# A start-up scatter-add per output slot on the GpSimd queue, with the `added` semaphore thresholds raised to match across GpSimd, Vector and Sync

A Trainium2 kernel in raw Bass, reviewed for correctness before it was run.

## The reference

~~~python
import numpy as np
import jax
import jax.numpy as jnp
def _softmax(x, axis=-1):
    return jax.nn.softmax(x, axis=axis)
def _gelu(x):
    return jax.nn.gelu(x, approximate=True)
def _silu(x):
    return jax.nn.silu(x)
def _sigmoid(x):
    return jax.nn.sigmoid(x)
def _layernorm(x, axis=-1, eps=1e-05):
    m = jnp.mean(x, axis=axis, keepdims=True)
    v = jnp.var(x, axis=axis, keepdims=True)
    return (x - m) / jnp.sqrt(v + eps)
def _scatter_add(tgt, idx, src, axis=0):
    return tgt.at[idx].add(src)
def _segment_sum(src, seg, n):
    return jax.ops.segment_sum(src, seg, n)
kernel_name = 'mk_lm_tower_d1_tok_ids768_r4_78cf5c'
def setup_inputs(seed: int=0):
    np.random.seed(seed)
    _w = jnp.asarray
    def _rec_inputs():
        import jax
        import jax.numpy as jnp
        _rk = jax.random.key(seed)
        x = jax.random.randint(jax.random.fold_in(_rk, 1), (8, 512), 0, 8000, jnp.int32)
        return x
    x = _rec_inputs()
    def _L0_tok_setup():
        import jax, jax.numpy as jnp
        import numpy as np
        N_QUBITS = 6
        N_LAYERS = 3
        DIM = 1 << N_QUBITS
        VOCAB = 8000
        EMBED = 192
        B, S = (16, 1024)
        def _cnot_perm(control, target):
            idx = np.arange(DIM)
            cbit = idx >> N_QUBITS - 1 - control & 1
            flipped = idx ^ 1 << N_QUBITS - 1 - target
            return np.where(cbit == 1, flipped, idx)
        _idx = np.arange(DIM)
        Z_SIGNS = np.stack([1.0 - 2.0 * (_idx >> N_QUBITS - 1 - q & 1) for q in range(N_QUBITS)], axis=1).astype(np.float32)
        def _apply_ry(state, theta, q):
            T = state.shape[0]
            left, right = (1 << q, 1 << N_QUBITS - 1 - q)
            s = state.reshape(T, left, 2, right)
            c = jnp.cos(theta * 0.5)[:, None, None]
            sn = jnp.sin(theta * 0.5)[:, None, None]
            a0, a1 = (s[:, :, 0, :], s[:, :, 1, :])
            out = jnp.stack([c * a0 - sn * a1, sn * a0 + c * a1], axis=2)
            return out.reshape(T, DIM)
        def _apply_rz(state, theta, q):
            T = state.shape[0]
            left, right = (1 << q, 1 << N_QUBITS - 1 - q)
            s = state.reshape(T, left, 2, right)
            ph = jnp.exp(1j * (theta * 0.5)).astype(state.dtype)[:, None, None]
            out = jnp.stack([jnp.conj(ph) * s[:, :, 0, :], ph * s[:, :, 1, :]], axis=2)
            return out.reshape(T, DIM)
        def _circuit_expvals(params):
            T = params.shape[0]
            state = jnp.zeros((T, DIM), dtype=jnp.complex64).at[:, 0].set(1.0)
            for layer in range(N_LAYERS):
                for q in range(N_QUBITS):
                    state = _apply_ry(state, params[:, layer, q, 0], q)
                    state = _apply_rz(state, params[:, layer, q, 1], q)
                if layer < N_LAYERS - 1:
                    for q in range(N_QUBITS - 1):
                        state = state[:, _cnot_perm(q, q + 1)]
                    if N_QUBITS > 2:
                        state = state[:, _cnot_perm(N_QUBITS - 1, 0)]
            probs = state.real ** 2 + state.imag ** 2
            return probs @ jnp.asarray(Z_SIGNS)
        key = jax.random.key(seed)
        k1, k2, k3, k4 = jax.random.split(key, 4)
        token_ids = jax.random.randint(k1, (B, S), 0, VOCAB)
        quantum_params = jax.random.normal(k2, (VOCAB, N_LAYERS, N_QUBITS, 2), dtype=jnp.float32) * 0.1
        post_w = jax.random.normal(k3, (EMBED, N_QUBITS), dtype=jnp.float32) / np.sqrt(N_QUBITS)
        post_b = jax.random.normal(k4, (EMBED,), dtype=jnp.float32) * 0.01
        return {'token_ids': token_ids, 'quantum_params': quantum_params, 'post_w': post_w, 'post_b': post_b}
    _L0_tok_all = _L0_tok_setup()
    _L0_tok_in = {k: v for k, v in _L0_tok_all.items() if k in ('quantum_params', 'post_w', 'post_b')}
    del _L0_tok_all
    def _L0_attn_setup():
        import math
        import jax, jax.numpy as jnp
        import numpy as np
        B, N, D_IN, D_OUT = (8, 512, 192, 192)
        key = jax.random.key(seed)
        k1, k2, k3 = jax.random.split(key, 3)
        x = jax.random.normal(k1, (B, N, D_IN), dtype=jnp.float32)
        W_qkv = jax.random.normal(k2, (D_IN, 3 * D_OUT), dtype=jnp.float32) * (1.0 / math.sqrt(D_IN))
        b_qkv = jax.random.normal(k3, (3 * D_OUT,), dtype=jnp.float32) * 0.02
        return {'x': x, 'W_qkv': W_qkv, 'b_qkv': b_qkv}
    _L0_attn_all = _L0_attn_setup()
    _L0_attn_in = {k: v for k, v in _L0_attn_all.items() if k in ('W_qkv', 'b_qkv')}
    del _L0_attn_all
    def _L0_ffn_setup():
        import jax, jax.numpy as jnp
        import numpy as np
        B, S, D, H, E, K = (1, 512, 192, 384, 8, 2)
        key = jax.random.key(seed)
        ks = jax.random.split(key, 6)
        scale_d = 1.0 / np.sqrt(D)
        scale_h = 1.0 / np.sqrt(H)
        return {'x': jax.random.normal(ks[0], (B, S, D), dtype=jnp.float32), 'Wg': jax.random.uniform(ks[1], (D, E), minval=-scale_d, maxval=scale_d, dtype=jnp.float32), 'W1': jax.random.uniform(ks[2], (E, D, H), minval=-scale_d, maxval=scale_d, dtype=jnp.float32), 'b1': jax.random.uniform(ks[3], (E, H), minval=-scale_d, maxval=scale_d, dtype=jnp.float32), 'W2': jax.random.uniform(ks[4], (E, H, D), minval=-scale_h, maxval=scale_h, dtype=jnp.float32), 'b2': jax.random.uniform(ks[5], (E, D), minval=-scale_h, maxval=scale_h, dtype=jnp.float32)}
    _L0_ffn_all = _L0_ffn_setup()
    _L0_ffn_in = {k: v for k, v in _L0_ffn_all.items() if k in ('Wg', 'W1', 'b1', 'W2', 'b2')}
    del _L0_ffn_all
    return {'x': x, 'L0_tok_quantum_params': _L0_tok_in['quantum_params'], 'L0_tok_post_w': _L0_tok_in['post_w'], 'L0_tok_post_b': _L0_tok_in['post_b'], 'L0_attn_W_qkv': _L0_attn_in['W_qkv'], 'L0_attn_b_qkv': _L0_attn_in['b_qkv'], 'L0_ffn_Wg': _L0_ffn_in['Wg'], 'L0_ffn_W1': _L0_ffn_in['W1'], 'L0_ffn_b1': _L0_ffn_in['b1'], 'L0_ffn_W2': _L0_ffn_in['W2'], 'L0_ffn_b2': _L0_ffn_in['b2']}
def reference(x, L0_tok_quantum_params, L0_tok_post_w, L0_tok_post_b, L0_attn_W_qkv, L0_attn_b_qkv, L0_ffn_Wg, L0_ffn_W1, L0_ffn_b1, L0_ffn_W2, L0_ffn_b2):
    import jax
    import jax.numpy as jnp
    def _L0_tok_ref(token_ids, quantum_params, post_w, post_b):
        import jax, jax.numpy as jnp
        import numpy as np
        N_QUBITS = 6
        N_LAYERS = 3
        DIM = 1 << N_QUBITS
        VOCAB = 8000
        EMBED = 192
        B, S = (16, 1024)
        def _cnot_perm(control, target):
            idx = np.arange(DIM)
            cbit = idx >> N_QUBITS - 1 - control & 1
            flipped = idx ^ 1 << N_QUBITS - 1 - target
            return np.where(cbit == 1, flipped, idx)
        _idx = np.arange(DIM)
        Z_SIGNS = np.stack([1.0 - 2.0 * (_idx >> N_QUBITS - 1 - q & 1) for q in range(N_QUBITS)], axis=1).astype(np.float32)
        def _apply_ry(state, theta, q):
            T = state.shape[0]
            left, right = (1 << q, 1 << N_QUBITS - 1 - q)
            s = state.reshape(T, left, 2, right)
            c = jnp.cos(theta * 0.5)[:, None, None]
            sn = jnp.sin(theta * 0.5)[:, None, None]
            a0, a1 = (s[:, :, 0, :], s[:, :, 1, :])
            out = jnp.stack([c * a0 - sn * a1, sn * a0 + c * a1], axis=2)
            return out.reshape(T, DIM)
        def _apply_rz(state, theta, q):
            T = state.shape[0]
            left, right = (1 << q, 1 << N_QUBITS - 1 - q)
            s = state.reshape(T, left, 2, right)
            ph = jnp.exp(1j * (theta * 0.5)).astype(state.dtype)[:, None, None]
            out = jnp.stack([jnp.conj(ph) * s[:, :, 0, :], ph * s[:, :, 1, :]], axis=2)
            return out.reshape(T, DIM)
        def _circuit_expvals(params):
            T = params.shape[0]
            state = jnp.zeros((T, DIM), dtype=jnp.complex64).at[:, 0].set(1.0)
            for layer in range(N_LAYERS):
                for q in range(N_QUBITS):
                    state = _apply_ry(state, params[:, layer, q, 0], q)
                    state = _apply_rz(state, params[:, layer, q, 1], q)
                if layer < N_LAYERS - 1:
                    for q in range(N_QUBITS - 1):
                        state = state[:, _cnot_perm(q, q + 1)]
                    if N_QUBITS > 2:
                        state = state[:, _cnot_perm(N_QUBITS - 1, 0)]
            probs = state.real ** 2 + state.imag ** 2
            return probs @ jnp.asarray(Z_SIGNS)
        b, s = token_ids.shape
        params = quantum_params[token_ids.reshape(-1)]
        ev = _circuit_expvals(params)
        emb = ev @ post_w.T + post_b
        return emb.reshape(b, s, -1)
    def _L0_attn_ref(x, W_qkv, b_qkv):
        import math
        import jax, jax.numpy as jnp
        import numpy as np
        B, N, D_IN, D_OUT = (8, 512, 192, 192)
        d_out = D_OUT
        qkv = jnp.einsum('bnd,de->bne', x, W_qkv) + b_qkv
        q = qkv[:, :, :d_out]
        k = qkv[:, :, d_out:2 * d_out]
        v = qkv[:, :, 2 * d_out:3 * d_out]
        scale = 1.0 / math.sqrt(d_out)
        scores = jnp.einsum('bqd,bkd->bqk', q, k) * scale
        attn = jax.nn.softmax(scores, axis=-1)
        context = jnp.einsum('bqk,bkd->bqd', attn, v)
        return context
    def _L0_ffn_ref(x, Wg, W1, b1, W2, b2):
        import jax, jax.numpy as jnp
        import numpy as np
        B, S, D, H, E, K = (1, 512, 192, 384, 8, 2)
        gate_scores = jnp.einsum('bsd,de->bse', x, Wg)
        topk_scores, topk_idx = jax.lax.top_k(gate_scores, K)
        topk_probs = jax.nn.softmax(topk_scores, axis=-1)
        h = jax.nn.gelu(jnp.einsum('bsd,edh->bseh', x, W1) + b1, approximate=False)
        y = jnp.einsum('bseh,eho->bseo', h, W2) + b2
        y_sel = jnp.take_along_axis(y, topk_idx[..., None], axis=2)
        return jnp.sum(topk_probs[..., None] * y_sel, axis=2)
    h = _L0_tok_ref(x, L0_tok_quantum_params, L0_tok_post_w, L0_tok_post_b)
    h = h + _L0_attn_ref(_layernorm(h, axis=-1), L0_attn_W_qkv, L0_attn_b_qkv)
    h = h + _L0_ffn_ref(_layernorm(h, axis=-1), L0_ffn_Wg, L0_ffn_W1, L0_ffn_b1, L0_ffn_W2, L0_ffn_b2)
    return h
_drawn_inputs = setup_inputs
def setup_inputs(seed=0):
    import zlib
    import numpy as np
    out = dict(_drawn_inputs(seed))
    spreads = {}
    factors = {'L0_tok_quantum_params': 3.93,
     'L0_tok_post_b': 5.867,
     'L0_attn_b_qkv': 3.886,
     'L0_ffn_b1': 7.289,
     'L0_ffn_b2': 3.471}
    for name, (base, spread) in spreads.items():
        noise = np.random.default_rng([zlib.crc32(name.encode()), seed]).standard_normal(out[name].shape)
        drawn = base * np.exp(spread * noise) if base else spread * noise
        out[name] = jnp.asarray(drawn.astype(out[name].dtype))
    for name, factor in factors.items():
        out[name] = (out[name] * factor).astype(out[name].dtype)
    return out
~~~

## The kernel before

This version passed the check below.

Parts that the change does not touch are left out, as marked.

~~~python
import itertools
import math
from contextlib import ExitStack
import numpy as np
import concourse.bass as bass
from concourse import mybir
ALU = mybir.AluOpType
ACT = mybir.ActivationFunctionType
AX = mybir.AxisListType
F32 = mybir.dt.float32
I32 = mybir.dt.int32
U32 = mybir.dt.uint32
BF16 = mybir.dt.bfloat16
QUBITS = 6
LAYERS = 3
ANGLES = LAYERS * QUBITS * 2
EPS = 1e-5
ROUNDER = 1.5 * 2.0 ** 23
TWO_PI_HIGH = 6.28125
TWO_PI_LOW = 2 * math.pi - TWO_PI_HIGH
PI_BELOW = 3.1415925
REDUCED = 10
TABLES_READY = 24
X_DONE = 52
CHAIN = 43
Z_SUPPORT = [list(range(1, QUBITS))] + [list(range(q + 1)) for q in range(1, QUBITS)]
X_SUPPORT = [[q, q + 1] for q in range(QUBITS - 1)] + [[QUBITS - 1, 0, 1]]
PAULI_CODE = {"I": 0, "Z": 1, "X": 2, "Y": 3}
# ... lines 29 to 83 left out
Z_STRINGS = at
PAIRS = QUBITS - 1
X_STRINGS = 9 * PAIRS + 27
# ... lines 87 to 99 left out
def build(nc, token_ids, angles, emb_w, qkv_w, gate_w, up_w, down_w, down_b, out):
    P = 128
    TOKENS = token_ids.shape[0] * token_ids.shape[1]
    BATCHES, SEQ = token_ids.shape
    D = qkv_w.shape[1] // 3
    D0, D1 = P, D - P
    K1 = D1 + 1
    TILES = SEQ // P
    T = TOKENS // P
    E = gate_w.shape[1]
    HID = up_w.shape[1] // E
    HC = HID // P
    SCALE = 1.0 / math.sqrt(D)
    REGION = TOKENS + P
    PAD_ROW = E * REGION
    WIDTH = D + 5
    NO_TOKEN = 1.0e6
    UNROLL = 4
    ROWS_KEPT = 3
    BLOCKS = -(-(2 * TOKENS // P + E - 1) // UNROLL) * UNROLL
    EV_STRIDE = P // TILES
    routed = nc.dram_tensor("routed", (PAD_ROW + P, WIDTH), F32, kind="Internal").ap()
# ... lines 122 to 125 left out
    with ctx:
        def sb(name, shape, dt=F32):
            return ctx.enter_context(nc.sbuf_tensor(name, shape, dt))
        def bank(name):
            return ctx.enter_context(nc.psum_tensor(name, [P, 512], F32))
        def sem(name):
            return ctx.enter_context(nc.semaphore(name))
# ... lines 133 to 237 left out
        skip = sb("skip", [P, E])
        ge = sb("ge", [P, E, BLOCKS])
        ge_w = sb("ge_w", [P, E - 1, BLOCKS])
        t_exp = sb("t_exp", [P, BLOCKS])
        t_row = sb("t_row", [P, BLOCKS])
        t_first = sb("t_first", [P, BLOCKS])
        t_i = sb("t_i", [P, 3, BLOCKS], I32)
        xb = sb("xb", [P, UNROLL, WIDTH])
        xbt0 = sb("xbt0", [P, P])
# ... lines 247 to 250 left out
        share_w = sb("share_w", [P, UNROLL, 2])
        dest = sb("dest", [P, UNROLL], I32)
        y_raw = sb("y_raw", [P, 2, D])
        y = sb("y", [P, UNROLL, D])
# ... lines 255 to 320 left out
        y_done = sem("y_done")
        added = [sem(f"added{i}") for i in range(UNROLL)]
        passed = sem("passed")
        def hold(eng):
# ... lines 325 to 327 left out
        def _(sp):
            sp.dma_start(ids[:, :, :], ids_view).then_inc(ids_in, 16)
            sp.dma_start(wqkv0[:, :], qkv_w[0:P, :]).then_inc(small_in, 16)
            sp.dma_start(wqkv1[:, :], qkv_w[P:D + 1, :]).then_inc(small_in, 16)
            sp.dma_start(wz[:, :, :], emb_w.rearrange("p (j d) -> p j d", j=TILES)).then_inc(small_in, 16)
            sp.dma_start(wg0[:, :], gate_w[0:P, :]).then_inc(small_in, 16)
            sp.dma_start(wg1[:, :], gate_w[P:D, :]).then_inc(small_in, 16)
            sp.dma_start(up0[:, :], up_w[0:P, :]).then_inc(up_in, 16)
            sp.dma_start(up1[:, :], up_w[P:D + 1, :]).then_inc(up_in, 16)
            sp.wait_ge(const_done, 1)
            sp.dma_start(routed[PAD_ROW:PAD_ROW + P, :], pad_rows[:, :]).then_inc(pads_out, 16)
            sp.wait_ge(ev_done, 1)
            sp.dma_start(down, down_w).then_inc(down_in, 16)
            sp.dma_start(down_bias, down_b.partition_broadcast(P)).then_inc(down_in, 16)
            with sp.Fori(0, BATCHES) as b:
                sp.wait_ge(h2_done, b * TILES + TILES)
                sp.dma_start(out_view[bass.ds(b, 1)].rearrange("o p f -> (o p) f"),
                             hres[:, bass.ds(b * TILES, TILES), :].rearrange("p j d -> p (j d)")).then_inc(h2_out, 16)
            sp.wait_ge(count_copied, 2)
            for e in range(E):
                rows = sp.value_load(count_i[0:1, e:e + 1], min_val=0, max_val=TOKENS)
                sp.dma_start(routed[bass.ds(rows + e * REGION, P), :], pad_rows[:, :]).then_inc(pads_out, 16)
            sp.wait_ge(pads_out, 16 * E + 16)
            sp.wait_ge(scattered, 16 * 2 * T)
            sp.wait_ge(table_done, 1)
            for n in range(UNROLL):
                row = sp.value_load(t_i[0:1, 1, n:n + 1], min_val=0, max_val=PAD_ROW)
                sp.dma_start(xb[:, n, :], routed[bass.ds(row, P), :]).then_inc(block_in[n], 16)
            with sp.Fori(0, BLOCKS // UNROLL - 1) as it:
                for n in range(UNROLL):
                    row = sp.value_load(t_i[0:1, 1, bass.ds((it + 1) * UNROLL + n, 1)], min_val=0, max_val=PAD_ROW)
                    sp.wait_ge(xbt_done, it * UNROLL + n + 1)
                    sp.wait_ge(share_done, (it * UNROLL + n) * 2 + 2)
                    sp.dma_start(xb[:, n, :], routed[bass.ds(row, P), :]).then_inc(block_in[n], 16)
            sp.wait_ge(h2_out, 16 * BATCHES)
            for n in range(UNROLL):
                sp.wait_ge(added[n], 16 * (BLOCKS // UNROLL))
        @block.gpsimd
        def _(pool):
            steps = [0]
            def step(instruction):
                steps[0] += 1
                instruction.then_inc(pool_step, 1)
            def join():
                pool.wait_ge(pool_step, steps[0])
            step(pool.memset(pad_rows[:, :], 0.0))
            join()
            pool.memset(pad_rows[:, WIDTH - 1:WIDTH], NO_TOKEN).then_inc(const_done, 1)
            pool.wait_ge(ids_in, 16)
            for t in range(T):
                b, j = divmod(t, TILES)
                pool.indirect_dma_start(out=theta[:, t, :], out_offset=None, in_=angles,
                                        in_offset=bass.IndirectOffsetOnAxis(ids[:, b, j:j + 1], 0)
                                        ).then_inc(angles_in, 16)
            step(pool.memset(ident[:, :], 0.0))
            step(pool.memset(ones[:, :], 1.0))
            step(pool.memset(minus_half[:, :], -0.5))
            step(pool.memset(ones_b[:, :], 1.0))
            step(pool.memset(so_far[:, :], 0.0))
            step(pool.iota(tok_i[:, :], [[SEQ, BATCHES], [1, TILES]], base=0, channel_multiplier=TILES))
            step(pool.iota(blk_i[:, :], [[1, BLOCKS]], base=0, channel_multiplier=0))
            step(pool.iota(exp_i[:, :], [[1, E]], base=0, channel_multiplier=0))
            join()
            step(pool.affine_select(out=ident[:, :], in_=ident[:, :], compare_op=ALU.not_equal, fill=1.0, base=0,
                                    pattern=[[-1, P]], channel_multiplier=1))
            step(pool.affine_select(out=before_f[:, :], in_=ones[:, :], compare_op=ALU.is_gt, fill=0.0, base=0,
                                    pattern=[[1, P]], channel_multiplier=-1))
            step(pool.tensor_copy(tok[:, :], tok_i[:, :]))
            step(pool.tensor_copy(blk[:, :], blk_i[:, :]))
            step(pool.tensor_copy(exp_f[:, :], exp_i[:, :]))
            join()
            step(pool.tensor_copy(before[:, :], before_f[:, :]))
            step(pool.tensor_scalar(region_f[:, :], exp_f[:, :], float(REGION), None, ALU.mult))
            join()
            pool.tensor_copy(exp_f[:, :], exp_i[:, :]).then_inc(const_done, 1)
# ... lines 403 to 422 left out
            by3 = x_str[:, :, :].rearrange("p (a b) t -> p a b t", b=3)
            xstep(pool.tensor_tensor(x_sum[:, :, :], by3[:, :, 0], by3[:, :, 1], ALU.add))
            xjoin()
            xstep(pool.tensor_tensor(x_sum[:, :, :], x_sum[:, :, :], by3[:, :, 2], ALU.add))
            xjoin()
            xstep(pool.tensor_tensor(x_sum[:, 0:3 * PAIRS], x_sum[:, 0:3 * PAIRS],
                                     rzy[:, 0:PAIRS].rearrange("p q a t -> p (q a) t"), ALU.mult))
            triple2 = x_sum[:, 3 * PAIRS:].rearrange("p (a b) t -> p a b t", b=3)
            xstep(pool.tensor_tensor(triple2, triple2, rzy[:, 0].unsqueeze(1).to_broadcast([P, 3, 3, T]), ALU.mult))
            xjoin()
            sum_by3 = x_sum[:, :, :].rearrange("p (a b) t -> p a b t", b=3)
            xstep(pool.tensor_tensor(x_sum2[:, :, :], sum_by3[:, :, 0], sum_by3[:, :, 1], ALU.add))
            xjoin()
            xstep(pool.tensor_tensor(x_sum2[:, :, :], x_sum2[:, :, :], sum_by3[:, :, 2], ALU.add))
            xjoin()
            xstep(pool.tensor_copy(x_exp[:, 0:PAIRS], x_sum2[:, 0:PAIRS]))
            xstep(pool.tensor_tensor(x_sum2[:, PAIRS:], x_sum2[:, PAIRS:], rzy[:, PAIRS], ALU.mult))
            xjoin()
            xstep(pool.tensor_tensor(x_exp[:, PAIRS], x_sum2[:, PAIRS], x_sum2[:, PAIRS + 1], ALU.add))
            xjoin()
            xstep(pool.tensor_tensor(x_exp[:, PAIRS], x_exp[:, PAIRS], x_sum2[:, PAIRS + 2], ALU.add))
            assert xsteps[0] == X_DONE, xsteps
            def copy_ev(b):
                if not (isinstance(b, int) and b == 0):
                    pool.wait_ge(evt_done, b)
                pool.tensor_copy(ev_b[:, :], ev[:, bass.ds(b * TILES, TILES), :].rearrange("p j e -> p (j e)")
                                 ).then_inc(ev_copied, 1)
            def rstd1(b):
                pool.wait_ge(var1_done, b + 1)
                pool.tensor_tensor(rs1[:, :], ve1[:, :], minus_half[:, :], ALU.pow).then_inc(rs1_done, 1)
            def rstd2(b, s):
                pool.wait_ge(var2_done, b * TILES + s + 1)
                pool.tensor_tensor(rs2[:, s % 2:s % 2 + 1], ve2[:, s % 2:s % 2 + 1], minus_half[:, 0:1], ALU.pow
                                   ).then_inc(rs2_done, 1)
            def scatter(b, kept):
                pool.wait_ge(slot_done, b + 1)
                hold(pool)
                for j in range(TILES):
                    for k in range(2):
                        pool.indirect_dma_start(out=routed, out_offset=bass.IndirectOffsetOnAxis(
                            slot[:, kept, k, j:j + 1], 0), in_=x2[:, kept, j, :], in_offset=None).then_inc(scattered, 16)
                pool.wait_ge(scattered, (b + 1) * (16 * 2 * TILES))
                pool.sem_inc(rows_free, 1)
            pool.sem_inc(rows_free, ROWS_KEPT - 1)
            pool.wait_ge(ev_done, 1)
            copy_ev(0)
            rstd1(0)
            def batch(b, kept, first=False, last=False):
                if not last:
                    copy_ev(b + 1)
                rstd2(b, 0)
                if not last:
                    rstd1(b + 1)
                rstd2(b, 1)
                rstd2(b, 2)
                rstd2(b, 3)
                if not first:
                    scatter(b - 1, (kept - 1) % ROWS_KEPT)
            batch(0, 0, first=True)
            with pool.Fori(0, (BATCHES - 2) // ROWS_KEPT) as i:
                for k in range(ROWS_KEPT):
                    batch(ROWS_KEPT * i + k + 1, (k + 1) % ROWS_KEPT)
            batch(BATCHES - 1, (BATCHES - 1) % ROWS_KEPT, last=True)
            scatter(BATCHES - 1, (BATCHES - 1) % ROWS_KEPT)
            pool.wait_ge(h2_out, 16 * BATCHES)
            pool.wait_ge(table_done, 1)
            with pool.Fori(0, BLOCKS // UNROLL) as it:
                for n in range(UNROLL):
                    m = it * UNROLL + n
                    first_of_expert = pool.value_load(t_i[0:1, 2, bass.ds(m, 1)], min_val=0, max_val=BLOCKS)
                    pool.wait_ge(y_done, m + 1)
                    for k in range(UNROLL):
                        pool.wait_ge(added[k], (first_of_expert + (UNROLL - 1 - k)) // UNROLL * 16)
                    hold(pool)
                    pool.indirect_dma_start(out=out_rows, out_offset=bass.IndirectOffsetOnAxis(dest[:, n:n + 1], 0),
                                            in_=y[:, n, :], in_offset=None, bounds_check=TOKENS - 1,
                                            oob_is_err=False, compute_op=ALU.add).then_inc(added[n], 16)
        @block.vector
        def _(dve):
            steps = [0]
            def step(instruction):
                steps[0] += 1
                instruction.then_inc(dve_step, 1)
            def join():
                dve.wait_ge(dve_step, steps[0])
            step(dve.memset(ev[:, :, :], 0.0))
            step(dve.memset(half_pi[:, :], math.pi / 2))
            dve.memset(xt1[D1:K1, :], 1.0)
            dve.memset(xbt1[D1:K1, :], 1.0)
            step(dve.memset(bloch[:, :, 0, :], 1.0))
            join()
            step(dve.memset(ev[:, :, QUBITS:QUBITS + 1], 1.0))
            dve.wait_ge(angles_in, 16 * T)
            step(dve.tensor_scalar(turns[:, :, :], theta[:, :, :], 1 / (2 * math.pi), ROUNDER, ALU.mult, ALU.add))
            join()
            step(dve.tensor_scalar(turned[:, :, :], turns[:, :, :], ROUNDER, TWO_PI_HIGH, ALU.subtract, ALU.mult))
            step(dve.tensor_scalar(folded[:, :, :], turns[:, :, :], ROUNDER, TWO_PI_LOW, ALU.subtract, ALU.mult))
            join()
            step(dve.tensor_tensor(theta[:, :, :], theta[:, :, :], turned[:, :, :], ALU.subtract))
            join()
            step(dve.tensor_tensor(theta[:, :, :], theta[:, :, :], folded[:, :, :], ALU.subtract))
            join()
            step(dve.tensor_scalar(turned[:, :, :], theta[:, :, :], PI_BELOW, -PI_BELOW, ALU.min, ALU.max))
            join()
            assert steps[0] == REDUCED
            step(dve.scalar_tensor_tensor(folded[:, :, :], turned[:, :, :], -1.0, turned[:, :, :], ALU.mult, ALU.max))
            def sin_of(layer, gate):
                first = (layer * QUBITS * 2) + gate
                return sine[:, first:first + 2 * QUBITS - 1:2, :]
# ... lines 532 to 538 left out
            step(dve.tensor_copy(ry[:, :, 0, :], cos_of(1, 0)))
            step(dve.tensor_scalar(ry[:, :, 1, :], sin_of(1, 0), -1.0, None, ALU.mult))
            step(dve.tensor_tensor(rzy[:, :, 0, :], cos_of(1, 1), cos_of(1, 0), ALU.mult))
            step(dve.tensor_scalar(rzy[:, :, 1, :], sin_of(1, 1), -1.0, None, ALU.mult))
            step(dve.tensor_tensor(rzy[:, :, 2, :], cos_of(1, 1), sin_of(1, 0), ALU.mult))
            join()
# ... lines 545 to 553 left out
            join()
            step(dve.tensor_scalar(tables[:, 64:128], tables[:, 0:64], -1.0, None, ALU.mult))
            join()
            assert steps[0] == TABLES_READY, steps
# ... lines 558 to 581 left out
            for q in range(QUBITS):
                k = 2 ** len(Z_SUPPORT[q])
                step(dve.tensor_reduce(z_exp[:, q], z_str[:, Z_BLOCK[q]:Z_BLOCK[q] + k].rearrange("p k t -> p t k"),
                                       AX.X, ALU.add))
            join()
            step(dve.tensor_tensor(z_exp[:, :, :], z_exp[:, :, :], cos_of(2, 0), ALU.mult))
# ... lines 588 to 597 left out
            dve.wait_ge(sw_done, 2)
            dve.tensor_scalar(score_w0[:, :], b0[:, 0:D + 1], SCALE, None, ALU.mult)
            dve.tensor_scalar(score_w1[:, :], b1[0:K1, 0:D + 1], SCALE, None, ALU.mult).then_inc(wt_copied, 1)
            base = steps[0]
            class Chain:
# ... lines 603 to 617 left out
            def emb_copy(b, half):
                dve.wait_ge(emb_done, 2 * b + half + 1)
                dve.tensor_copy(hres[:, bass.ds(b * TILES + 2 * half, 2), :],
                                b0[:, 0:2 * D].rearrange("p (j d) -> p j d", j=2)).then_inc(emb_copied, 1)
            def stats1(b):
                dve.wait_ge(emb_copied, 2 * b + 2)
                hold(dve)
                for j in range(TILES):
                    chain.step(dve.bn_stats(bn1[:, j, :], hres[:, bass.ds(b * TILES + j, 1), :].rearrange("p o d -> p (o d)")))
                chain.join_held()
                for j in range(TILES):
                    chain.step(dve.bn_aggr(mv1[:, j, :], bn1[:, j, :]))
                chain.join()
                dve.tensor_scalar(ve1[:, :], mv1[:, :, 1], EPS, None, ALU.add).then_inc(var1_done, 1)
            def norm1(b):
                dve.wait_ge(rs1_done, b + 1)
                if not (isinstance(b, int) and b == 0):
                    dve.wait_ge(xt_done, b)
                for j in range(TILES):
                    last = dve.tensor_scalar(x1[:, j, :], hres[:, bass.ds(b * TILES + j, 1), :].rearrange(
                        "p o d -> p (o d)"), mv1[:, j, 0:1], rs1[:, j:j + 1], ALU.subtract, ALU.mult)
                last.then_inc(x1_done, 1)
# ... lines 640 to 659 left out
            def residual(b, s):
# ... lines 661 to 665 left out
                row = hres[:, bass.ds(i, 1), :].rearrange("p o d -> p (o d)")
                dve.scalar_tensor_tensor(row, b7[:, 0:D], rinv[:, c:c + 1], row, ALU.mult, ALU.add).then_inc(h2_done, 1)
                dve.wait_ge(h2_done, i + 1)
                hold(dve)
# ... lines 670 to 672 left out
                chain.join()
                dve.tensor_scalar(ve2[:, c:c + 1], mv2[:, c, 1:2], EPS, None, ALU.add).then_inc(var2_done, 1)
            def logit_copy(b):
                dve.wait_ge(logit_done, b * TILES + TILES)
                dve.tensor_copy(logit[:, :, :].rearrange("p j e -> p (j e)"),
                                b1[:, 256:256 + TILES * E]).then_inc(logit_copied, 1)
            def route_a(b, par):
# ... lines 680 to 701 left out
                chain.join()
                chain.step(dve.tensor_tensor(here[:, :], ahead[:, 3, :], both[:, 3, :], ALU.add))
                chain.join()
                dve.tensor_copy(here_b[:, :], here[:, :]).then_inc(mask_done, 1)
            def rank_copy(b):
                dve.wait_ge(rank_done, b + 1)
                dve.tensor_tensor(rank[:, :], b1[:, 288:288 + E], region_f[:, :], ALU.add).then_inc(rank_copied, 1)
            def route_b(b, par):
                dve.wait_ge(gap_exp, b + 1)
                chain.step(dve.tensor_scalar(gap_1[:, :], gap_e[:, :], 1.0, None, ALU.add))
                chain.join()
                chain.step(dve.reciprocal(x2[:, par, :, D + 2], gap_1[:, :]))
                chain.join()
                chain.step(dve.tensor_tensor(x2[:, par, :, D + 3], x2[:, par, :, D + 2], gap_e[:, :], ALU.mult))
                chain.step(dve.tensor_tensor(so_far[:, :], so_far[:, :], here[:, :], ALU.add))
                dve.wait_ge(rank_copied, b + 1)
                chain.step(dve.tensor_tensor(place[:, :, :], ahead[:, :, :],
                                             rank[:, :].unsqueeze(1).to_broadcast([P, TILES, E]), ALU.add))
                chain.join()
                chain.step(dve.tensor_tensor(slot_e[:, :, :, :], mask[:, :, :, :],
                                             place[:, :, :].unsqueeze(1).to_broadcast([P, 2, TILES, E]), ALU.mult))
                chain.join()
                chain.step(dve.tensor_reduce(slot_f[:, :, :], slot_e[:, :, :, :], AX.X, ALU.add))
                chain.join()
                dve.tensor_copy(slot[:, par, :, :], slot_f[:, :, :]).then_inc(slot_done, 1)
# ... lines 727 to 736 left out
            val_copy(0, 1)
            def batch(b, kept, first=False, last=False):
                before_kept = (kept - 1) % ROWS_KEPT
                chain.begin(b)
                if not first:
                    dve.wait_ge(rows_free, b)
                for s in range(TILES):
# ... lines 744 to 747 left out
                    elif not first:
                        norm2(b - 1, before_kept, TILES - 1)
                    if s == 1 and not last:
                        emb_copy(b + 1, 1)
                    pt_copy(b, s)
                    if s == 1 and not first:
                        logit_copy(b - 1)
                    if s == 0 and not last:
                        emb_copy(b + 1, 0)
                    if s == 1 and not last:
                        stats1(b + 1)
                    if s == 2 and not first:
                        rank_copy(b - 1)
                    if s == 2 and not last:
                        norm1(b + 1)
                    residual(b, s)
                    if s == 1 and not first:
                        route_a(b - 1, before_kept)
                    if s == 3 and not first:
                        route_b(b - 1, before_kept)
                if not last:
# ... lines 769 to 786 left out
            dve.wait_ge(count_copied, 2)
            chain.step(dve.tensor_scalar(count[:, :], count[:, :], float(P - 1), None, ALU.add))
            chain.join()
            chain.step(dve.tensor_copy(nblk_i[:, :], count[:, :]))
            chain.join()
            chain.step(dve.tensor_scalar(nblk_i[:, :], nblk_i[:, :], 7, None, ALU.arith_shift_right))
            chain.join()
            chain.step(dve.tensor_copy(nblk[:, :], nblk_i[:, :]))
            chain.join()
            chain.step(dve.tensor_copy(cum[:, 0, :], nblk[:, :]))
            chain.step(dve.tensor_scalar(skip[:, :], nblk[:, :], -float(P), float(REGION), ALU.mult, ALU.add))
            chain.join()
            c = 0
            for shift in (1, 2, 4):
                chain.step(dve.tensor_copy(cum[:, 1 - c, 0:shift], cum[:, c, 0:shift]))
                chain.step(dve.tensor_tensor(cum[:, 1 - c, shift:E], cum[:, c, shift:E], cum[:, c, 0:E - shift], ALU.add))
                chain.join()
                c = 1 - c
            chain.step(dve.tensor_tensor(ge[:, :, :], blk[:, :].unsqueeze(1).to_broadcast([P, E, BLOCKS]),
                                         cum[:, c, :].unsqueeze(2).to_broadcast([P, E, BLOCKS]), ALU.is_ge))
            chain.join()
            past = ge[:, 0:E - 1, :]
            chain.step(dve.tensor_reduce(t_exp[:, :], past.rearrange("p e m -> p m e"), AX.X, ALU.add))
            for values, result in ((skip, t_row), (nblk, t_first)):
                chain.step(dve.tensor_tensor(ge_w[:, :, :], past, values[:, 0:E - 1].unsqueeze(2).to_broadcast(
                    [P, E - 1, BLOCKS]), ALU.mult))
                chain.join()
                chain.step(dve.tensor_reduce(result[:, :], ge_w[:, :, :].rearrange("p e m -> p m e"), AX.X, ALU.add))
                chain.join()
            chain.step(dve.scalar_tensor_tensor(t_row[:, :], blk[:, :], float(P), t_row[:, :], ALU.mult, ALU.add))
            chain.join()
            chain.step(dve.tensor_scalar(t_row[:, :], t_row[:, :], -float(PAD_ROW), None, ALU.add))
            chain.join()
            chain.step(dve.tensor_tensor(ge_w[:, 0, :], t_row[:, :], ge[:, E - 1, :], ALU.mult))
            chain.join()
            chain.step(dve.tensor_tensor(t_row[:, :], t_row[:, :], ge_w[:, 0, :], ALU.subtract))
            chain.join()
            chain.step(dve.tensor_scalar(t_row[:, :], t_row[:, :], float(PAD_ROW), None, ALU.add))
            chain.join()
            dve.tensor_copy(t_i[:, 0, :], t_exp[:, :])
            dve.tensor_copy(t_i[:, 2, :], t_first[:, :])
            dve.tensor_copy(t_i[:, 1, :], t_row[:, :]).then_inc(table_done, 1)
            def share_of(m, n, round_of):
                dve.wait_ge(block_in[n], round_of * 16)
                dve.scalar_tensor_tensor(share_w[:, n, :], xb[:, n, D:D + 2], t_exp[:, bass.ds(m, 1)],
                                         xb[:, n, D + 2:D + 4], ALU.is_equal, ALU.mult,
                                         accum_out=share[:, n:n + 1]).then_inc(share_done, 1)
                dve.tensor_copy(dest[:, n:n + 1], xb[:, n, D + 4:D + 5]).then_inc(share_done, 1)
            def ht_copy(m):
                dve.wait_ge(ht_done, m + 1)
                dve.tensor_copy(hid_t[:, :], b3[:, 0:HID]).then_inc(ht_copied, 1)
            def finish(m, n, e):
                dve.wait_ge(y_mm, m + 1)
                dve.tensor_tensor(y_raw[:, n % 2, :], (b5, b6)[n % 2][:, 0:D],
                                  down_bias[:, bass.ds(e * D, D)], ALU.add).then_inc(y_read, 1)
                dve.wait_ge(y_read, m + 1)
                dve.wait_ge(share_done, m * 2 + 2)
                dve.tensor_scalar(y[:, n, :], y_raw[:, n % 2, :], share[:, n:n + 1], None, ALU.mult
                                  ).then_inc(y_done, 1)
            dve.wait_ge(down_in, 32)
            dve.wait_ge(table_done, 1)
            share_of(0, 0, 1)
            def expert_block(m, n, it, more, first):
                e = dve.value_load(t_i[0:1, 0, bass.ds(m, 1)], min_val=0, max_val=E - 1)
                ht_copy(m)
                if more:
                    if not (first and n < UNROLL - 1):
                        dve.wait_ge(added[(n + 1) % UNROLL], (it + (n + 1) // UNROLL) * 16)
                    share_of(m + 1, (n + 1) % UNROLL, it + 1 + (n + 1) // UNROLL)
                finish(m, n, e)
            rounds = BLOCKS // UNROLL
            for n in range(UNROLL):
                expert_block(n, n, 0, True, True)
            with dve.Fori(1, rounds - 1) as it:
                for n in range(UNROLL):
                    expert_block(it * UNROLL + n, n, it, True, False)
            for n in range(UNROLL):
                expert_block((rounds - 1) * UNROLL + n, n, rounds - 1, n < UNROLL - 1, False)
        @block.scalar
        def _(act):
            act.wait_ge(dve_step, REDUCED)
            act.activation(sine[:, :, :], turned[:, :, :].rearrange("p t f -> p f t"), ACT.Sin).then_inc(trig_done, 1)
            act.wait_ge(dve_step, REDUCED + 1)
            act.activation(cosine[:, :, :], folded[:, :, :].rearrange("p t f -> p f t"), ACT.Sin,
                           bias=half_pi[:, 0:1], scale=-1.0).then_inc(trig_done, 1)
            def evt_copy(b):
                act.wait_ge(evt_done, b + 1)
                act.copy(ev_t[:, :], b2[:, 0:P]).then_inc(evt_copied, 1)
            def xt_copy(b):
                act.wait_ge(xt_done, b + 1)
                act.copy(xt0[:, :], b2[:, :])
                act.copy(xt1[0:D1, :], b3[0:D1, :]).then_inc(xt_copied, 1)
            def tq_copy(b):
                act.wait_ge(tq_done, b + 1)
                act.copy(tq0[:, :], b2[:, :])
                act.copy(tq1[:, :], b3[0:K1, :]).then_inc(tq_copied, 1)
            def softmax(b, s):
                i = b * TILES + s
                act.wait_ge(max_done, i + 1)
                if not (isinstance(b, int) and b == 0 and s < 2):
                    act.wait_ge(h2_done, i - 1)
                act.activation(prob[:, s % 2, :], (b4, b5)[s % 2][:, :], ACT.Exp, bias=nmax[:, s % 2:s % 2 + 1],
                               accum_out=rsum[:, s % 2:s % 2 + 1]).then_inc(exp_done, 1)
            def x2t_copy(b, s):
# ... lines 891 to 898 left out
            tq_copy(0)
            def batch(b, first=False, last=False):
                softmax(b, 0)
                if not last:
# ... lines 903 to 931 left out
            xbt_copy(0)
            with act.Fori(0, BLOCKS // UNROLL - 1) as it:
                for n in range(UNROLL):
                    gelu(it * UNROLL + n, n)
                    xbt_copy(it * UNROLL + n + 1)
            for n in range(UNROLL):
                gelu(BLOCKS - UNROLL + n, n)
                if n < UNROLL - 1:
                    xbt_copy(BLOCKS - UNROLL + n + 1)
        @block.tensor
        def _(pe):
# ... lines 943 to 951 left out
            for dst, cols in ((b0, slice(0, P)), (b1, slice(P, D + 1))):
                m = cols.stop - cols.start
                pe.matmul(dst[0:m, 0:D + 1], wqk_t0[:, 0, cols], wqk_t0[:, 1, :], start=True, stop=False)
                pe.matmul(dst[0:m, 0:D + 1], wqk_t1[:, 0, cols], wqk_t1[:, 1, :], start=False, stop=True
                          ).then_inc(sw_done, 1)
            pe.wait_ge(wt_copied, 5)
            def ev_transpose(b):
                pe.wait_ge(ev_copied, b + 1)
                if not (isinstance(b, int) and b == 0):
                    pe.wait_ge(tq_copied, b)
                pe.transpose(b2[:, 0:P], ev_b[:, :], ident[:, :]).then_inc(evt_done, 1)
            def embed(b, half):
                if half == 0:
                    pe.wait_ge(evt_copied, b + 1)
                    if not (isinstance(b, int) and b == 0):
                        pe.wait_ge(val_copied, 2 * b)
                else:
# ... lines 969 to 978 left out
            def score_factor(b):
                pe.wait_ge(xt_copied, b + 1)
                for dst, cols in ((b2, slice(0, P)), (b3, slice(P, D + 1))):
                    m = cols.stop - cols.start
                    pe.matmul(dst[0:m, :], score_w0[:, cols], xt0[:, :], start=True, stop=False)
                    mm = pe.matmul(dst[0:m, :], score_w1[:, cols], xt1[:, :], start=False, stop=True)
                mm.then_inc(tq_done, 1)
            def values(b, half):
# ... lines 987 to 990 left out
                for j in range(2):
                    t = slice((2 * half + j) * P, (2 * half + j + 1) * P)
                    pe.matmul(b0[:, j * D:(j + 1) * D], xt0[:, t], wqkv0[:, 2 * D:3 * D], start=True, stop=False)
                    mm = pe.matmul(b0[:, j * D:(j + 1) * D], xt1[:, t], wqkv1[:, 2 * D:3 * D], start=False, stop=True)
                mm.then_inc(val_done, 1)
            def scores(b, s):
                i = b * TILES + s
                if s == 0:
                    pe.wait_ge(tq_copied, b + 1)
                if not (isinstance(b, int) and b == 0 and s < 2):
                    pe.wait_ge(exp_done, i - 1)
                t = slice(s * P, (s + 1) * P)
                dst = (b4, b5)[s % 2]
                pe.matmul(dst[:, :], tq0[:, t], xt0[:, :], start=True, stop=False)
                pe.matmul(dst[:, :], tq1[:, t], xt1[:, :], start=False, stop=True).then_inc(score_done, 1)
            def p_transposes(b, s):
                i = b * TILES + s
# ... lines 1008 to 1032 left out
            def gate(b, s):
                pe.wait_ge(x2t_copied, b * TILES + s + 1)
                dst = b1[:, 256 + s * E:256 + (s + 1) * E]
                pe.matmul(dst, x2t0[:, :], wg0[:, :], start=True, stop=False)
                pe.matmul(dst, x2t1[:, :], wg1[:, :], start=False, stop=True).then_inc(logit_done, 1)
            def ranks(b):
                pe.wait_ge(mask_done, b + 1)
                pe.matmul(b1[:, 288:288 + E], before[:, :], here_b[:, :], start=True, stop=False)
                pe.matmul(b1[:, 288:288 + E], ones_b[:, :], so_far[:, :], start=False, stop=True).then_inc(rank_done, 1)
            ev_transpose(0)
            embed(0, 0)
# ... lines 1044 to 1048 left out
            values(0, 1)
            def batch(b, kept, first=False, last=False):
                scores(b, 1)
                if not last:
# ... lines 1053 to 1102 left out
            def up_proj(m, n):
# ... lines 1104 to 1106 left out
                pe.matmul(dst, xbt0[:, :], up0[:, bass.ds(e * HID, HID)], start=True, stop=False)
                pe.matmul(dst, xbt1[:, :], up1[:, bass.ds(e * HID, HID)], start=False, stop=True).then_inc(up_done, 1)
            def hid_transposes(m, n):
                pe.wait_ge(gelu_done, m + 1)
# ... lines 1111 to 1127 left out
            block_transposes(1, 1, 1)
            def expert_block(m, n, it, ahead1, ahead2, first):
                hid_transposes(m, n)
                if ahead1:
# ... lines 1132 to 1143 left out
def kernel(x, L0_tok_quantum_params, L0_tok_post_w, L0_tok_post_b, L0_attn_W_qkv, L0_attn_b_qkv, L0_ffn_Wg,
# ... lines 1145 to 1170 left out
    for name in arrays:
        arrays[name] = np.ascontiguousarray(arrays[name])
        aps.append(nc.dram_tensor(name, arrays[name].shape, mybir.dt.from_np(arrays[name].dtype),
                                  kind="ExternalInput").ap())
    out = nc.dram_tensor("out", (x.shape[0], x.shape[1], embed), F32, kind="ExternalOutput").ap()
# ... lines 1176 to 1179 left out
~~~

## The change

Each of the four expert-output slots gets one harmless scatter-add early in the kernel. Its indices are all `TOKENS`, so the bounds check drops every row, and its data is zero. Every `added[n]` therefore starts the expert phase at 16, and each later threshold grows by 16. The Vector engine can then use one uniform wait before it reuses a slot, with no special case for the first trip.

~~~diff
--- before.py
+++ after.py
@@ -360,9 +360,9 @@
                     sp.wait_ge(share_done, (it * UNROLL + n) * 2 + 2)
                     sp.dma_start(xb[:, n, :], routed[bass.ds(row, P), :]).then_inc(block_in[n], 16)
             sp.wait_ge(h2_out, 16 * BATCHES)
             for n in range(UNROLL):
-                sp.wait_ge(added[n], 16 * (BLOCKS // UNROLL))
+                sp.wait_ge(added[n], 16 * (BLOCKS // UNROLL) + 16)
         @block.gpsimd
         def _(pool):
             steps = [0]
             def step(instruction):
@@ -462,8 +462,15 @@
                         pool.indirect_dma_start(out=routed, out_offset=bass.IndirectOffsetOnAxis(
                             slot[:, kept, k, j:j + 1], 0), in_=x2[:, kept, j, :], in_offset=None).then_inc(scattered, 16)
                 pool.wait_ge(scattered, (b + 1) * (16 * 2 * TILES))
                 pool.sem_inc(rows_free, 1)
+            step(pool.memset(dest[:, :], TOKENS))
+            step(pool.memset(y[:, :, :], 0.0))
+            join()
+            for n in range(UNROLL):
+                pool.indirect_dma_start(out=out_rows, out_offset=bass.IndirectOffsetOnAxis(dest[:, n:n + 1], 0),
+                                        in_=y[:, n, :], in_offset=None, bounds_check=TOKENS - 1,
+                                        oob_is_err=False, compute_op=ALU.add).then_inc(added[n], 16)
             pool.sem_inc(rows_free, ROWS_KEPT - 1)
             pool.wait_ge(ev_done, 1)
             copy_ev(0)
             rstd1(0)
@@ -491,9 +498,9 @@
                     m = it * UNROLL + n
                     first_of_expert = pool.value_load(t_i[0:1, 2, bass.ds(m, 1)], min_val=0, max_val=BLOCKS)
                     pool.wait_ge(y_done, m + 1)
                     for k in range(UNROLL):
-                        pool.wait_ge(added[k], (first_of_expert + (UNROLL - 1 - k)) // UNROLL * 16)
+                        pool.wait_ge(added[k], (first_of_expert + (UNROLL - 1 - k)) // UNROLL * 16 + 16)
                     hold(pool)
                     pool.indirect_dma_start(out=out_rows, out_offset=bass.IndirectOffsetOnAxis(dest[:, n:n + 1], 0),
                                             in_=y[:, n, :], in_offset=None, bounds_check=TOKENS - 1,
                                             oob_is_err=False, compute_op=ALU.add).then_inc(added[n], 16)
@@ -844,15 +851,15 @@
                 dve.tensor_scalar(y[:, n, :], y_raw[:, n % 2, :], share[:, n:n + 1], None, ALU.mult
                                   ).then_inc(y_done, 1)
             dve.wait_ge(down_in, 32)
             dve.wait_ge(table_done, 1)
+            dve.wait_ge(added[0], 16)
             share_of(0, 0, 1)
             def expert_block(m, n, it, more, first):
                 e = dve.value_load(t_i[0:1, 0, bass.ds(m, 1)], min_val=0, max_val=E - 1)
                 ht_copy(m)
                 if more:
-                    if not (first and n < UNROLL - 1):
-                        dve.wait_ge(added[(n + 1) % UNROLL], (it + (n + 1) // UNROLL) * 16)
+                    dve.wait_ge(added[(n + 1) % UNROLL], (it + (n + 1) // UNROLL) * 16 + 16)
                     share_of(m + 1, (n + 1) % UNROLL, it + 1 + (n + 1) // UNROLL)
                 finish(m, n, e)
             rounds = BLOCKS // UNROLL
             for n in range(UNROLL):
~~~

## The check

The check is the build for the chip, then a run in the instruction-level simulator with its race detector on. The run must end, and the outputs must be finite and agree with the reference within bounds. The ways it can end:

A. it passes
B. a data race: two accesses to the same memory (SBUF, PSUM or DRAM) that nothing orders, a PSUM bank conflict among them
C. a semaphore race: a wait that different increments can meet, or an increment or clear that is not ordered with a wait and can change what the wait sees
D. deadlock or hang: instructions wait on each other for ever, whether the build finds the cycle, the simulator stops, or the run times out
E. NaN or inf turns up in an output or on the way
F. wrong values: finite, but they differ from the reference by more than the check allows
G. a read of memory that was never written or still holds another tile's data, or an access out of bounds
H. the build refuses the kernel: no space, an operand or instruction that the hardware rules do not allow, or a check of the builder such as low-precision accumulation
I. the chip stops the program with an error

## The review, before the run

**Shapes and counts.** `TOKENS` is 8·512 = 4096. `BLOCKS` is ceil(71/4)·4 = 72, so each slot has 18 rounds. Each `added[n]` now ends at 16 + 18·16 = 304, which is what SP waits for (`16 * (BLOCKS // UNROLL) + 16`).

**Vector waits on `added`.**
- Before `share_of(m + 1, …)`, slot (n+1)%4 has had r = it + (n+1)//4 real scatters plus the start-up one. The threshold is r·16 + 16.
- At m=0, n=0, `added[1]` must reach 16. At n=3, `added[0]` must reach 32, which is start-up plus block 0.
- Slot 0's first use has no preceding block, and `dve.wait_ge(added[0], 16)` covers it.

**GpSimd waits on `added`.** Slot k has (first + 3 − k)//4 blocks below `first_of_expert`, plus one start-up increment. With first = 0, all four thresholds are 16, so every start-up DMA has landed before a real add is issued.

**Two DMAs in flight on one semaphore.** The Trainium skill's DMA page warns that partial increments of two transfers can meet one wait. Real DMA m on slot n follows `y_done >= m + 1`. Vector reaches that only after waiting for the slot's earlier DMA, the start-up one included. At most one DMA is therefore pending per `added[n]`.

**`dest` and `y`.**
- GpSimd writes both with `memset`, and `join()` waits for `pool_step` before the DMAs read them. The visible steps number 16, so the join waits for 18. That also covers the ordering between Q7 cores.
- The first Vector write of `dest[:, n]` follows a wait on `added[n]`.
- The write of `y[:, n, :]` in `finish` comes later in the same Vector stream, so it is covered too.
- Both tensors are wholly initialised. They have their own `sb(...)` allocations, and no alias is visible.

**Deadlock.** GpSimd does not wait on the start-up DMAs until the final loop. Their only prerequisites are the two memsets, beyond GpSimd's earlier instructions, none of which waits on `added`. `pool.sem_inc(rows_free, ROWS_KEPT - 1)` is only slightly later. No cycle appears.

**Bounds.** `bounds_check=TOKENS - 1` admits 0..4095, and 4096 is the first index rejected. A DMA with every row dropped is already exercised: used blocks never exceed 71 of 72, so at least one trailing block reads 128 `NO_TOKEN` rows and still increments its semaphore. The integer memset of an I32 tile looks ordinary.

**Least trusted: `out_rows`.**
- The old code waited for `h2_out` before any scatter-add. The start-up DMAs now run with no ordering against SP's first `out_view` stores, because SP waits only on `h2_done`.
- If one valid row of these stores were addressed, this would be a genuine race. The skill's DMA page says an accumulate reads and later writes its destination with nothing held between. It would also read output that had not been written.
- Here all 128 indices of each DMA are 4096, so no row of `out` is read or written.
- What remains is whether the detector charges an indirect DMA with its whole destination tensor. The passing version argues against that. SP writes `routed[bass.ds(rows + e * REGION, P), :]` without waiting for `scattered`, and no visible wait orders GpSimd's last scatter into `routed` against it.
- Likewise, eight scatters per batch and several adds of one expert are outstanding together. Those patterns are clean only with row-exact footprints. The adds with `NO_TOKEN` rows suggest dropped rows do not count.

**Missing `hold(pool)`.** The start-up DMA follows a constant-valued wait, as the `angles` gather does after `ids_in`, and that gather also has no `hold`.

**Numerics.** The real adds are unchanged, and their order across experts is kept. Each add to a row still follows the store of `hres`, through `pool.wait_ge(h2_out, 16 * BATCHES)`.

Chances: A 80%, B 10%, C 2%, D 2%, E 1%, F 1%, G 2%, H 2%, I 0%.

Forecast: A

## The result

The version passed the check.

## Which parts matter

Each of these was run through the same check:

- the change without its part at lines 364 to 364 (from `sp.wait_ge(added[n], 16 * (BLOCKS // UNROLL))`) of the kernel before: passed the check
- the change without its part at lines 466 to 466 (from `pool.sem_inc(rows_free, ROWS_KEPT - 1)`) of the kernel before: deadlocked ("DeadlockException: Deadlock detected! / simulate(): machine quiescent with 6 timeline(s) still parked — deadlock: /   core 0 I-2440: parked on SemWait { wait: SyncWait { sync_type: semaphore, id: 169, ant_name: Some("added0"), wait_mode: sem_ge_imm, wait_value: Some(16), wait_reg: None }, receive_overhead_ns: 11 }")
- the change without its part at lines 495 to 495 (from `pool.wait_ge(added[k], (first_of_expert + (UNROLL - 1 - k)) // UNROLL `) of the kernel before: failed with a data race ("RaceCondition: Single-core race (core 0) / READ(out) without proper synchronization with prior op WRITE(out) that updates added3 to 272, but this READ only waited on added3 >= 256. Both are SDMA packets (numbered per (queue, engine) ring, over the whole run, in the order their producers registered them): prior is packet #163 on SWDGE queue 0 (qPoolDynamic) engine 15; current is packet #165 on SWDGE queue 0 (qPoolDynamic) engine 8: different SDMA engines of one queue, and nothing but a waited semaphore orders packets across engines. Remedy: wait the earli")

## Why

The change adds one extra increment of 16 to each `added[n]` and raises every threshold by 16. It holds because the extra add really lands, every threshold that matters moves with it, and the extra add touches no row of `out`.

**The start-up adds themselves.** With the block at line 466 left out, the run deadlocked on `added0` with value 16. In the code shown, the only immediate wait with that value on that semaphore is Vector's `dve.wait_ge(added[0], 16)`.
- Vector stands there, ahead of `share_of(0, 0, 1)` and of the first `finish`, which increments `y_done`.
- GpSimd's only other increment of `added[0]` sits in its last loop, behind `pool.wait_ge(y_done, m + 1)`.
- So Vector waits for GpSimd's add, and GpSimd waits for Vector's `y_done`.

In the full change the start-up adds are issued before `copy_ev(0)`. Beyond GpSimd's earlier instructions, none of which waits on `added` in the code shown, they need only two memsets and `join()`, so no cycle forms. The tool reports six parked timelines and the excerpt names one.

**GpSimd's thresholds.** Slot k holds (first + 3 − k)//4 blocks below `first_of_expert`, so the wait must be 16 times that, plus 16. With the `+ 16` left out, the run failed: the write took `added3` to 272 and the read had waited only for 256.
- 272 is 16 for the start-up add plus 16 real adds. The sixteenth real add on slot 3 is block 63.
- 256 is the unshifted threshold for a first block of 64 to 67.
- The unshifted wait therefore stood one real add short, and another expert's accumulate could read `out` before block 63's add had landed.

Vector's own waits cover part of this gap. Before `finish(m)` increments `y_done`, Vector has waited for the add of block m − 3, as long as another block follows. Nearer blocks of another expert are ordered by GpSimd's wait alone. Why this pair was the first reported is not settled.

**Reuse of `dest` and `y`.** The start-up adds read what the memsets wrote, and Vector later overwrites it. Slot 0 is guarded by `dve.wait_ge(added[0], 16)`. Slots 1 to 3 are guarded in the first round by `(it + (n + 1) // UNROLL) * 16 + 16`, which gives 16. At n = 3 the same expression gives 32 on `added[0]`, the start-up add plus block 0. An unshifted threshold there would let `share_of` overwrite `dest` while the previous add may still be reading it (not run). Dropping the slot 0 wait would leave `dest[:, 0:1]` rewritten with no wait on the start-up add's semaphore (not run).

**Start-up adds against the stores to `out`.** In the code shown, no semaphore orders their completion against SP's first `out_view` stores. They are safe because `dest` is filled with `TOKENS`, 4096, and `bounds_check=TOKENS - 1` drops every row. The full change passed with the detector on, which fits these DMAs not being charged with rows of `out`. A fill value from 0 to 511 would have addressed a real row of the first batch, with no wait between the add and its store (not run).

**SP's last wait.** 16 + 18·16 = 304 is the full count. With the old 288 the run still passed, so the check does not see this line. In the code shown, no other `wait_ge` covers the last add on slot 3, block 71. GpSimd's waits reach the last adds of the other slots, blocks 68 to 70, only for an expert that starts past them. Whether the simulator finishes outstanding DMAs before it compares is not settled.

## On a chip

A simulator pass leaves open whether a chip drops every row of an accumulate whose indices are all out of bounds and still posts the full 16; nothing shown settles that. The Trainium skill's DMA page says an accumulate reads its destination and writes it later with nothing held between, so the start-up adds are harmless beside the stores to `out` only if no row is touched. By the code shown, SP's 304 is the only `wait_ge` on the last add of slot 3, and the only one sure to cover the last adds of the other slots.

## The review in hindsight

The forecast was right. The deciding step was the one on `out_rows`: it found that nothing orders the start-up adds against the first `out_view` stores, then closed the point with "all 128 indices of each DMA are 4096, so no row of `out` is read or written". It also argued from patterns in the passing version that the detector works by rows, and the pass agrees.

The count "(first + 3 − k)//4 blocks below `first_of_expert`, plus one start-up increment" is the arithmetic that the race without the GpSimd `+ 16` confirms, 256 against 272. The line "Their only prerequisites are the two memsets, beyond GpSimd's earlier instructions, none of which waits on `added`" is why the full change does not meet the deadlock seen without them.

The review checked SP's 304 as a sum but did not ask what depends on it. In the code shown it is the only `wait_ge` sure to cover the last add of each slot, and the run with 288 shows that the check would not have caught the old value left in place. That is a small omission and does not affect the forecast.

## What to carry to other kernels

When a change gives a semaphore an extra early increment, list every wait on it in every engine and recompute each one, because an unshifted wait can pass one real completion too early. Here that was a race in one engine and invisible to the check in another, so a pass does not prove that every threshold was moved. Check too that the extra increment has a producer that does not itself sit behind the new wait; without one, this kernel deadlocked.
